# A change to a kernel

A Trainium2 kernel in raw Bass. Each change is traced through the code before it is run; then its result is given, and at the end why.

## The inputs

The reference program's inputs, by name, type and shape:

~~~text
x: float32 [3125, 128]
src: int32 [53125]
dst: int32 [53125]
edge_attr_32: float32 [53125, 32]
L0_gnn_W: float32 [128, 128]
L0_gnn_att: float32 [256]
L0_gnn_bias: float32 [128]
L1_gnn_Wq: float32 [128, 128]
L1_gnn_bq: float32 [128]
L1_gnn_Wk: float32 [128, 128]
L1_gnn_bk: float32 [128]
L1_gnn_Wv: float32 [128, 128]
L1_gnn_bv: float32 [128]
L1_gnn_We: float32 [32, 8]
L1_gnn_be: float32 [8]
L1_gnn_Wo: float32 [128, 128]
L1_gnn_bo: float32 [128]
L1_gnn_gamma: float32 [128]
L1_gnn_beta: float32 [128]
~~~

## The kernel

This version passes the check below. Parts that the changes do not touch are left out, as marked.

~~~python
from contextlib import ExitStack
import concourse.bass as bass
from concourse import mybir
F32 = mybir.dt.float32
BF16 = mybir.dt.bfloat16
I32 = mybir.dt.int32
ALU = mybir.AluOpType
ACT = mybir.ActivationFunctionType
AX = mybir.AxisListType
NODES, EDGES, F, ED, H = 3125, 53125, 128, 32, 8
DH = F // H
P = 128
BN = 125
BLOCKS = NODES // BN
TILES = -(-EDGES // P)
FULL = EDGES // P
REST = EDGES - FULL * P
GV = P // H
GROUPS = -(-(TILES + BLOCKS - 1) // GV)
VISITS = GROUPS * GV
USED = TILES + BLOCKS - 1
LASTQ = -(-(USED - (GROUPS - 1) * GV) // (P // 32))
QUARTERS = 4 * (GROUPS - 1) + LASTQ
SUMMED = QUARTERS * 4
UNROLL = 3
QV = 4
# ... lines 27 to 29 left out
SLOT = DH + 2
W0 = F + H
W1 = 2 * F
ROW = 2 * P + 2
ATTR_C = 16
AG = -(-TILES // ATTR_C)
# ... lines 36 to 39 left out
CHUNKS = [(s, min(3, BLOCKS - s)) for s in range(0, BLOCKS, 3)]
PAIRS = -(-BLOCKS // 2)
FOURS = -(-BLOCKS // 4)
NORM_CHUNKS = 3
KV_BEHIND = 3
# ... lines 45 to 50 left out
def gnn_kernel(nc, x, src, dst, edge_attr, w0, att, bias0, wq, bq, wk, bk, wv, bv, we, be, wo, bo, gamma,
# ... lines 52 to 55 left out
    def sem(name):
        return ctx.enter_context(nc.semaphore(name))
    def wait(eng, s, value):
        if not isinstance(value, int) or value > 0:
            if isinstance(s, Signal):
                eng.wait_ge(s.s, s.base + value)
            else:
                eng.wait_ge(s, value)
    with ctx:
        edge_rows = nc.dram_tensor("edge_rows", (TILES + 1, ROW), I32, kind="Internal").ap()
        bias_rows = nc.dram_tensor("bias_rows", (TILES + 1, P * H), F32, kind="Internal").ap()
        attr_tail = nc.dram_tensor("attr_tail", (AG * ATTR_C, ED), F32, kind="Internal").ap()
        lid_rows = nc.dram_tensor("lid_rows", (VISITS, P), BF16, kind="Internal").ap()
        table0 = nc.dram_tensor("table0", (NODES, W0), F32, kind="Internal").ap()
        table1 = nc.dram_tensor("table1", (NODES, W1), F32, kind="Internal").ap()
        xs = sb("xs", [BN, BLOCKS, F])
        hn = sb("hn", [BN, BLOCKS, F])
        h0b = sb("h0b", [P, VISITS * H])
        h0 = h0b[0:BN, 0:BLOCKS * W0].rearrange("p (b f) -> p b f", f=W0)
        ebias = h0b[:, 0:VISITS * H].rearrange("p (v h) -> p v h", h=H)
        nd = sb("nd", [BN, BLOCKS, 2 * H])
        nd3 = sb("nd3", [BN, BLOCKS, 3, 2 * H], BF16)
        acc = sb("acc", [BN, BLOCKS, H * SLOT])
        qe = sb("qe", [P, VISITS * H])
        eb_nat = qe[:, 0:VISITS * H]
        q_sb = qe[0:BN, 0:BLOCKS * F].rearrange("p (b f) -> p b f", f=F)
        G = sb("G", [P, UNROLL, GV, W1])
        kv = G[0:BN, :, :, :].rearrange("p u v f -> p (u v f)")[:, 0:BLOCKS * W1].rearrange(
            "p (b f) -> p b f", f=W1)
        work = G[0:BN, :, :, :].rearrange("p u v f -> p (u v f)")[:, 0:BLOCKS * F].rearrange(
            "p (b f) -> p b f", f=F)
        work2 = G[0:BN, :, :, :].rearrange("p u v f -> p (u v f)")[:, BLOCKS * F:2 * BLOCKS * F].rearrange(
# ... lines 88 to 92 left out
        S = sb("S", [P, UNROLL, GV, BN])
# ... lines 94 to 97 left out
        prod = sb("prod", [P, UNROLL, QV * F])
        attr_in = prod
# ... lines 100 to 117 left out
        HT_all = S_flat[:, 0:BLOCKS * BN]
        dst_nat, before_, below, cuts, lid_v, cmpb, iota_i, lid_b_ = views(S_flat, 0, (
            (TILES // QV, (QV * P,), I32), (TILES // QV, (2 * (BLOCKS - 1), QV), F32), (TILES // QV, (2, BLOCKS - 1), F32),
            (VP, (7, BLOCKS - 1), F32), (VP, (VK, P), F32), (VP, (3 * VK, BLOCKS - 1), F32), (P, (P,), I32),
# ... lines 122 to 125 left out
        nst_, rows_f = views(PV[:, :, :, :].rearrange("p v h k -> p (v h k)"), 0, (
            (BN, (6, BLOCKS * H), F32), (VP, (VK, ROW), F32)))
        nst = nst_.rearrange("p k (b h) -> p k b h", h=H)
        pen = sb("pen", [P, GROUPS, P + 1], BF16)
# ... lines 130 to 132 left out
        first_lid = sb("first_lid", [H, GROUPS])
# ... lines 134 to 156 left out
        thr_row = sb("thr_row", [P, BLOCKS - 1])
        thr_i = sb("thr_i", [P, BLOCKS - 1], I32)
# ... lines 159 to 161 left out
        ones_b = sb("ones_b", [P, BN], BF16)
# ... lines 163 to 171 left out
        tidx = sb("tidx", [VP, VK], I32)
        chain_b = sb("chain_b", [VP, 2, VK, H])
        w0n = sb("w0n", [F, F])
        attc = sb("attc", [P, 2])
        attblk = sb("attblk", [P, 2 * H])
        WA = sb("WA", [P, F + 2 * H])
        Wqkv = sb("Wqkv", [P, 3 * F])
        Wo = sb("Wo", [P, F])
        WeBD = sb("WeBD", [P, QV, H])
        rowv = sb("rowv", [BN, 7, F])
        be_r = sb("be_r", [P, H])
        st = sb("st", [BN, 6, BLOCKS])
# ... lines 184 to 189 stand in the diff
        ms = bank[4:6]
        sT = bank[6]
        sm = bank[7]
        s_dst, s_w0, s_w, s_er, s_bz, s_acc0, s_eps = (sem(n) for n in (
            "dst_in", "first_weights_in", "weights_in", "edge_rows_out", "bias_pad_out", "sums_cleared", "eps_set"))
        s_x = [sem(f"x_in{k}") for k in range(len(X_PARTS))]
        s_tail = sem("attr_tail_out")
        s_r = sem("rows_of_weights_in")
        s_attr = [sem(f"attr_in{k}") for k in range(UNROLL)]
        s_rows = sem("rows_in")
        s_const = sem("constants")
        s_pool = sem("pool_done")
        s_v = sem("vector_done")
        s_fl, s_cuts = sem("tiles_below"), sem("tiles_below_summed")
        s_tidx, s_rowsf, s_vlid = sem("tile_index"), sem("rows_as_float"), sem("visit_ids")
        s_lidb, s_lidout = sem("row_ids"), sem("row_ids_out")
        s_lid = [sem(f"row_ids_in{u}") for u in range(UNROLL)]
        s_vt, s_vte = sem("visit_transposes"), sem("visit_copies")
        s_pent, s_pene = sem("pen_spread"), sem("pen_copied")
        s_penfree = sem("pen_bank_free")
        s_idx0 = sem("first_indices")
        s_watt, s_wps, s_wc = sem("att_blocks"), sem("weights_products"), sem("weights_ready")
        s_tab = [sem("table0_out"), sem("table1_out")]
# ... lines 213 to 218 stand in the diff
        LOOP_SEMS = dict(S_ready=QUARTERS, distances=QUARTERS, t_done=QUARTERS, st_ready=QUARTERS, expanded=QUARTERS, qk_done=0,
                         score_parts=GROUPS, scores_ready=GROUPS, es_ready=GROUPS, scoreT=GROUPS, esT_ready=GROUPS,
                         smax_ready=GROUPS, edge_scans=2 * GROUPS, rh_ready=GROUPS, hop1=GROUPS, x_done=GROUPS,
                         carry=GROUPS, u_done=GROUPS, hop2=GROUPS, cc_mul=GROUPS, cc_done=GROUPS, f_done=GROUPS,
                         m_done=GROUPS, dd_ready=2 * GROUPS, p_ready=GROUPS, ps_ready=GROUPS, pT=GROUPS, pcols=GROUPS,
                         pv_ready=QUARTERS, mm_done=SUMMED, acc_added=SUMMED, df=2 * GROUPS, r8_ready=GROUPS,
                         ohf_ready=GROUPS, al_mm=GROUPS, al_ready=GROUPS, rescaled=GROUPS,
                         pcur_ready=GROUPS, rows_added=BLOCKS)
        loop_sem = {k: sem(k) for k in LOOP_SEMS}
        class Layer:
            def __init__(self, n):
                self.sem = {k: sem(f"{k}_{n}") for k in NODE_SEMS} | loop_sem
# ... lines 231 to 233 left out
        L = [Layer(0), Layer(1)]
        s_gath = [[sem(f"gathered_{u}_{j}") for j in range(GV // QV)] for u in range(UNROLL)]
        a_T, a_Te, a_mm, a_out = sem("attrT_ps"), sem("attrT"), sem("bias_mm"), sem("bias_sb")
# ... lines 237 to 240 left out
        def quarters(g):
            return 0 if g < 0 or g >= GROUPS else LASTQ if g == GROUPS - 1 else 4
        def gathered(n, u, j, i):
            rounds = sum(j < quarters(g) for g in range(u, GROUPS, UNROLL))
            return 16 * QV * (i + 1 + n * rounds)
        def node_bank(k):
            return (ex + ms)[k % 4]
        def run_groups(step, behind=2):
            for g in range(GROUPS + behind):
                step(g, g % UNROLL, g // UNROLL, quarters(g), 0 < g <= GROUPS, quarters(g - 2))
        def has_attr(g, new):
            return new > 0 and not (isinstance(g, int) and g >= AG)
        def attr_done(q):
            return min(q + 1, AG) if isinstance(q, int) else q + 1
        @block.sync
        def _(sp):
            x_v = x.rearrange("(b p) f -> p b f", p=BN)
            def load_x(k):
                b0, b1 = CHUNKS[X_PARTS[k][0]][0], sum(CHUNKS[X_PARTS[k][1] - 1])
                for lo, hi in NODE_PARTS:
                    sp.dma_start(xs[lo:hi, b0:b1, :], x_v[lo:hi, b0:b1, :]).then_inc(s_x[k], 16)
# ... lines 262 to 270 left out
            def table_rows(n):
                b0, nb = CHUNKS[n]
                wait(sp, L[0]["feat_out"], n + 1)
                for lo, hi in NODE_PARTS:
                    sp.dma_start(table0_v[lo:hi, b0:b0 + nb, :], h0[lo:hi, b0:b0 + nb, :]).then_inc(s_tab[0], 16)
            for k, w in enumerate((wq, wk, wv)):
                sp.dma_start(Wqkv[:, F * k:F * k + F], w).then_inc(s_w, 16)
# ... lines 278 to 282 left out
            sp.dma_start(attr_tail[m:AG * ATTR_C, :], ones[0:AG * ATTR_C - m, 0:ED]).then_inc(s_tail, 16)
# ... lines 284 to 296 left out
            sp.wait_ge(s_penfree, -(-GROUPS // 3))
            def step(g, u, i, new, mid, old):
# ... lines 299 to 303 left out
                to = attr_in[:, u, :]
                for lo, hi in ((0, 112), (112, 127)):
                    sp.dma_start(to[lo:hi, :],
                                 bass.AP(tensor=edge_attr.tensor, offset=lo * TILES * ED + g * (ATTR_C * ED),
                                         ap=[[TILES * ED, hi - lo], [1, ATTR_C * ED]])).then_inc(s_attr[u], 16)
                sp.dma_start(to[127:128, :], bass.AP(tensor=attr_tail.tensor, offset=g * (ATTR_C * ED),
                                                     ap=[[ATTR_C * ED, 1], [1, ATTR_C * ED]])).then_inc(s_attr[u], 16)
            run_groups(step, behind=0)
            sp.wait_ge(a_out, AG)
# ... lines 313 to 315 left out
            for p in range(PAIRS):
                b = slice(2 * p, min(2 * p + 2, BLOCKS))
                wait(sp, s_kvb, p + 1)
                for lo, hi in NODE_PARTS:
                    sp.dma_start(table1_v[lo:hi, b, :], kv[lo:hi, b, :]).then_inc(s_tab[1], 16)
            out_v = out.rearrange("(b p) f -> p b f", p=BN)
            for n, (b0, nb) in enumerate(CHUNKS):
                sp.wait_ge(s_res, n + 1)
                for lo, hi in NODE_PARTS:
                    sp.dma_start(out_v[lo:hi, b0:b0 + nb, :], work[lo:hi, b0:b0 + nb, :]).then_inc(s_out, 16)
# ... lines 326 to 332 left out
        def _(pool):
            n = [0]
            Rep4 = Rep.rearrange("p r (v h) -> p r v h", h=H)
            def then(ins):
                n[0] += 1
                ins.then_inc(s_pool, 1)
                pool.wait_ge(s_pool, n[0])
            then(pool.memset(dst_nat[96:TILES // QV, :], NODES - 1))
            pool.memset(pad_i[0:1, 0, 0:P], 0).then_inc(s_pool, 1)
            pool.memset(pad_i[0:1, 0, P:P + 2], -1).then_inc(s_pool, 1)
            pool.memset(pad_i[0:1, 1, :], PAD_DST).then_inc(s_pool, 1)
            n[0] += 3
            then(pool.memset(ones[:, :], 1.0))
            pool.sem_inc(s_const, 1)
            pool.memset(ident[:, :], 0.0).then_inc(s_pool, 1)
            pool.memset(HselT[:, :, :], 0.0).then_inc(s_pool, 1)
            pool.memset(Rep, 0.0).then_inc(s_pool, 1)
            n[0] += 3
            then(pool.memset(E0[:, :], 0.0))
            pool.iota(iota_i[:, :], pattern=[[1, P]], base=0, channel_multiplier=0).then_inc(s_pool, 1)
            pool.iota(thr_i[:, :], pattern=[[BN, BLOCKS - 1]], base=BN, channel_multiplier=0).then_inc(s_pool, 1)
            pool.iota(vcol_i[:, :], pattern=[[VP, VK]], base=0, channel_multiplier=1).then_inc(s_pool, 1)
# ... lines 355 to 359 left out
            pool.sem_inc(s_const, 1)
# ... lines 361 to 364 left out
            for t, w, k in ((headmask, H, DH), (Vsel, GV, H)):
# ... lines 366 to 369 left out
            pool.sem_inc(s_const, 1)
# ... lines 371 to 375 left out
            for k, b in enumerate((bias0, bq, bk, bv, bo, gamma, beta)):
                pool.dma_start(rowv[:, k, :], b.rearrange("(a f) -> a f", a=1).to_broadcast([BN, F])).then_inc(s_r, 16)
            pool.dma_start(be_r[:, :], be.rearrange("(a f) -> a f", a=1).to_broadcast([P, H])).then_inc(s_r, 16)
            pool.wait_ge(s_v, 1)
# ... lines 380 to 411 left out
            def gathers(n, table, w):
                s = L[n]
                for g in range(GROUPS):
                    u = g % UNROLL
                    for j in range(quarters(g)):
                        if n == 1 and g == UNROLL - 1 and j == 0:
                            pool.wait_ge(s_ebt, VK * H)
                        wait(pool, s["pv_ready"], 4 * (g - UNROLL) + j + 1)
                        for v in range(QV * j, QV * j + QV):
                            pace(n, g, v)
                            pool.indirect_dma_start(
                                G[:, u, v, 0:w], None, table,
                                bass.IndirectOffsetOnAxis(ap=idx_all[:, g * GV + v:g * GV + v + 1], axis=0)
                            ).then_inc(s_gath[u][j], 16)
            pool.wait_ge(s_idx0, 1)
            pool.wait_ge(s_tab[0], 32 * len(CHUNKS))
            gathers(0, table0, W0)
            pool.wait_ge(s_ebout, 16)
            pool.wait_ge(s_bz, 16)
            wait(pool, L[0]["pv_ready"], 4 * (GROUPS - 1))
# ... lines 432 to 441 stand in the diff
            for k in range(2):
                act.dma_start(attc[:, k:k + 1], att.rearrange("(t p a) -> t p a", p=P, a=1)[k]).then_inc(s_w0, 16)
            act.dma_start(edge_rows[0:FULL, 0:P], src[0:FULL * P].rearrange("(t c) -> t c", c=P)).then_inc(s_er, 16)
            act.dma_start(edge_rows[1:FULL, P:ROW],
                          bass.AP(tensor=dst.tensor, offset=P - 1, ap=[[P, FULL - 1], [1, P + 2]])).then_inc(s_er, 16)
            act.wait_ge(s_const, 1)
            act.dma_start(edge_rows[0:1, P + 1:ROW], dst[0:P + 1].rearrange("(a c) -> a c", a=1)).then_inc(s_er, 16)
            act.dma_start(edge_rows[FULL:FULL + 1, 0:REST], src[FULL * P:EDGES].rearrange("(a c) -> a c", a=1)).then_inc(s_er, 16)
            act.dma_start(edge_rows[FULL:FULL + 1, P:P + 1 + REST],
                         dst[FULL * P - 1:EDGES].rearrange("(a c) -> a c", a=1)).then_inc(s_er, 16)
            act.dma_start(edge_rows[0:1, P:P + 1], pad_i[0:1, 0, P:P + 1]).then_inc(s_er, 16)
            act.dma_start(edge_rows[FULL:FULL + 1, REST:P], pad_i[0:1, 0, 0:P - REST]).then_inc(s_er, 16)
            act.dma_start(edge_rows[FULL + 1:FULL + 2, 0:P], pad_i[0:1, 0, 0:P]).then_inc(s_er, 16)
# ... lines 455 to 459 left out
            act.activation(WA[:, 0:F], sm[:, 0:F], ACT.Copy).then_inc(s_wc, 1)
            act.activation(WA[:, F:F + 2 * H], sm[:, F:F + 2 * H], ACT.Copy).then_inc(s_wc, 1)
# ... lines 462 to 465 left out
            def normalised(s, c, to, source, func):
                wait(act, s["scales"], c + 1)
                b0, nb = CHUNKS[c]
                for b in range(b0, b0 + nb):
                    last = act.activation(to[:, b, :], source[:, b, :], func, bias=st[:, 1, b:b + 1], scale=st[:, 5, b:b + 1])
                last.then_inc(s.sem["hn"], 1)
            def features0(n):
                b0, nb = CHUNKS[n]
                wait(act, L[0]["feat"], n + 1)
                got = ex[n % 2][0:BN, 0:nb * (F + 2 * H)].rearrange("p (b f) -> p b f", b=nb)
                act.activation(h0[:, b0:b0 + nb, :], got[:, :, 0:W0], ACT.Copy).then_inc(L[0].sem["feat_out"], 1)
                act.activation(nd[:, b0:b0 + nb, 0:H], got[:, :, W0:W0 + H], ACT.Copy).then_inc(L[0].sem["feat_done"], 1)
            for k in range(len(CHUNKS) + 3):
                if k < len(CHUNKS):
                    spread(L[0], k)
                if 0 <= k - 1 < len(CHUNKS):
                    normalised(L[0], k - 1, hn, xs, ACT.Relu)
# ... lines 483 to 485 left out
            act.activation(idx_all[:, 0:VISITS], tp[0][:, 0:VISITS], ACT.Copy).then_inc(s_vte, 1)
            act.activation(lid[:, :], tp[1][:, 0:VISITS], ACT.Copy).then_inc(s_vte, 1)
            act.wait_ge(s_vte, 2)
            act.sem_inc(s_idx0, 1)
            act.wait_ge(s_vt, 3)
            for k, w in enumerate((H * SLOT, F, 3 * 2 * H)):
                act.activation(offs[k], ex[0][0:1, 0:VISITS], ACT.Copy, scale=float(w)).then_inc(s_vte, 1)
            act.wait_ge(s_vt, 4)
            for k in range(2):
                to = chain_pen[:, k, :].rearrange("p (g v) -> p g v", v=GV)
                act.activation(to[:, :, ::-1] if k else to, bank[4 + k][0:H, 0:VISITS].rearrange("p (g v) -> p g v", v=GV),
                               ACT.Copy, scale=BIG).then_inc(s_vte, 1)
            act.wait_ge(s_vt, 5)
            act.activation(first_lid[:, :], sm[0:H, 256:256 + GROUPS], ACT.Copy).then_inc(s_vte, 1)
            for c in range(-(-GROUPS // 3)):
                ng = min(3, GROUPS - 3 * c)
                act.wait_ge(s_pent, c + 1)
                wait(act, s_penfree, c - 1)
                act.activation(prod[:, c % 2, 0:ng * (P + 2)], ms[c % 2][:, 0:ng * (P + 2)], ACT.Copy,
                               scale=BIG).then_inc(s_pene, 1)
            def layer(n):
# ... lines 507 to 517 left out
                def evac(g, j):
                    wait(act, s["t_done"], 4 * g + j + 1)
                    wait(act, s["expanded"], 4 * (g - 1) + j + 1)
                    act.activation(ST[:, QV * j:QV * j + QV, :], tp[j % 2][0:BN, :].rearrange("p (v e) -> p v e", v=QV),
                                   ACT.Copy).then_inc(s.sem["st_ready"], 1)
                def step(g, u, i, new, mid, old):
# ... lines 524 to 526 left out
                    if mid and n == 0:
                        wait(act, s["scoreT"], q + 1)
                        wait(act, s["dd_ready"], 2 * q)
                        act.activation(esT[:, :], sT[:, P:2 * P], ACT.Copy).then_inc(s.sem["esT_ready"], 1)
# ... lines 531 to 547 left out
                    if n == 0 and mid and q < AG:
                        wait(act, a_mm, q + 1)
                        act.activation(eb_nat[:, bass.ds(q * (ATTR_C * H), ATTR_C * H)], sm[:, 256:256 + ATTR_C * H],
                                       ACT.Copy).then_inc(a_out, 1)
                    if new:
                        if n == 0 and has_attr(g, new):
                            wait(act, a_T, g + 1)
                            wait(act, a_mm, g)
                            act.activation(attrT[:, :], tp[0][:, :], ACT.Copy).then_inc(a_Te, 1)
# ... lines 557 to 560 left out
                    if new:
                        wait(act, s["m_done"], g - UNROLL + 1)
                        if n == 0:
                            wait(act, s["ps_ready"], g - UNROLL + 1)
                        act.activation(pcur[:, u, :], pen_f[:, bass.ds(g * (P + 1), P + 1)], ACT.Copy).then_inc(s.sem["pcur_ready"], 1)
                    if n and quarters(g + 1):
                        one_hot(g + 1, following, 1)
                    if mid:
                        wait(act, s["pT"], q + 1)
                        wait(act, s["mm_done"], GV * q)
                        act.activation(PV[:, :, :, DH:DH + k].rearrange("p v h k -> p (v h) k"),
                                       sT[:, 2 * P:(2 + k) * P].rearrange("p (k c) -> p c k", k=k), ACT.Copy).then_inc(s.sem["pcols"], 1)
                run_groups(step)
# ... lines 574 to 587 stand in the diff
            act.wait_ge(s_qmm, FOURS)
            layer(1)
            def msgs_transposed(n):
                act.wait_ge(s_fT, n + 1)
                wait(act, s_fo, n - 1)
                nb = CHUNKS[n][1]
                act.activation(HT[:, n % 2, 0:nb * BN], tp[n % 2][:, 0:nb * BN], ACT.Copy).then_inc(s_fTe, 1)
            for k in range(len(CHUNKS) + 3):
                if k < len(CHUNKS):
                    msgs_transposed(k)
                if 0 <= k - 2 < len(CHUNKS):
                    spread(F_, k - 2)
                if 0 <= k - 3:
                    normalised(F_, k - 3, work, hn, ACT.Identity)
        @block.tensor
        def _(pe):
# ... lines 604 to 606 left out
            pe.matmul(bank[2][0:VP, 0:2 * (BLOCKS - 1)], ones[0:t4, 0:VP], below[:, :, :].rearrange("p w b -> p (w b)"),
# ... lines 608 to 611 left out
            def transposes(s, n, b0, nb):
                wait(pe, s["hn"], n + 1)
                wait(pe, s["hT"], n - 1)
                for k in range(nb):
                    last = pe.transpose(tp[n % 2][:, k * BN:k * BN + BN], hn[:, b0 + k, :], ident[0:BN, 0:BN])
                last.then_inc(s.sem["hT_ps"], 1)
            wait(pe, s_wc, 2)
            def features(n):
# ... lines 620 to 625 left out
                last.then_inc(L[0].sem["feat"], 1)
            for n, (b0, nb) in enumerate(CHUNKS):
# ... lines 628 to 651 left out
            pe.matmul(sm[0:H, 256:256 + GROUPS], E0[:, :], lid[:, 0:VISITS:GV], start=True, stop=True).then_inc(s_vt, 1)
            pe.wait_ge(s_const, 3)
            pe.wait_ge(s_vte, 7)
            for c in range(-(-GROUPS // 3)):
                wait(pe, s_pene, c - 1)
                for g in range(3 * c, min(3 * c + 3, GROUPS)):
# ... lines 658 to 661 left out
            def layer(n):
# ... lines 663 to 665 left out
                def spread_ids(g, u, i, j):
# ... lines 667 to 671 left out
                    pe.matmul(tp[j % 2][0:BN, :], ones_b[32 * u:32 * u + 1, :], lid_ring[32 * u:32 * u + 1, j * QV * P:(j + 1) * QV * P],
# ... lines 673 to 679 left out
                def expand(g, j):
# ... lines 681 to 685 left out
                    for k in range(QV):
                        v = QV * j + k
                        off = pe.snap(regs[v], min_val=0, max_val=(BLOCKS - 1) * width)
# ... lines 689 to 705 left out
                def step(g, u, i, new, mid, old):
# ... lines 707 to 757 left out
                    if n == 0 and mid and q < AG:
# ... lines 759 to 763 left out
                        last.then_inc(a_mm, 1)
# ... lines 765 to 795 left out
                        if n == 0:
                            wait(pe, a_out, attr_done(q))
                        pe.matmul(sm[0:BN, 128:128 + H], OHF[:, :], R8[:, :], start=True, stop=True).then_inc(s.sem["al_mm"], 1)
                    if 2 * old > 7:
                        sums(g, u, 7)
                run_groups(step)
            pe.wait_ge(s_w, 16 * 4)
            pe.wait_ge(s_r, 16 * 12)
            wait(pe, L[0]["feat_done"], len(CHUNKS) + 1)
            layer(0)
            def keys_values(n):
                b0, nb = CHUNKS[n]
                wait(pe, L[1]["hT"], n + 1)
# ... lines 809 to 816 stand in the diff
                    keys_values(n - 1)
            keys_values(len(CHUNKS) - 1)
            for i in range(FOURS):
                wait(pe, s_kvb, max(p + 1 for p in range(PAIRS) if p % 4 == i % 4))
                wait(pe, s_q, i - 3)
                for b in range(4 * i, min(4 * i + 4, BLOCKS)):
                    last = pe.matmul(node_bank(i)[0:BN, (b % 4) * F:(b % 4 + 1) * F], HT_all[:, b * BN:b * BN + BN],
                                     Wqkv[:, 0:F], start=True, stop=True)
                last.then_inc(s_qmm, 1)
            wait(pe, L[1]["hT"], len(CHUNKS))
            pe.wait_ge(s_ebin, 16 * VK)
            for h in range(H):
                wait(pe, s_ebe, h - 1)
# ... lines 830 to 842 left out
            for n, (b0, nb) in enumerate(CHUNKS):
# ... lines 844 to 852 left out
        def _(ve):
            n_v = [0]
            def then(ins):
                n_v[0] += 1
                ins.then_inc(s_v, 1)
                ve.wait_ge(s_v, n_v[0])
            regs = [ve.alloc_register(f"ve_off{k}") for k in range(GV)]
            ve.memset(WeBD[:, :, :], 0.0).then_inc(s_v, 1)
            ve.memset(D[:, :, :, :], LOW).then_inc(s_v, 1)
            n_v[0] += 2
            ve.memset(eps[:, :], 1e-5).then_inc(s_eps, 1)
            nb_ = BLOCKS - 1
            t4 = TILES // QV
            ve.wait_ge(s_const, 2)
            ve.tensor_copy(thr_row[:, :], thr_i[:, :]).then_inc(s_v, 1)
            n_v[0] += 1
            ve.memset(ones_b[:, :], 1.0).then_inc(s_v, 1)
            n_v[0] += 1
# ... lines 871 to 873 left out
            then(ve.tensor_tensor(before_.rearrange("p (w b) k -> p w b k", w=2),
                                  FL[:, :, :].unsqueeze(2).to_broadcast([t4, 2, nb_, QV]),
                                  thr_row[0:t4, :].unsqueeze(1).unsqueeze(3).to_broadcast([t4, 2, nb_, QV]), ALU.is_lt))
            ve.tensor_reduce(below.rearrange("p w b -> p (w b)"), before_, AX.X, ALU.add).then_inc(s_fl, 1)
            ve.tensor_scalar(vstat[:, 0, :], vcol[:, :], FAR, None, op0=ALU.subtract).then_inc(s_v, 1)
            ve.memset(cuts[:, 6, :], 0.0).then_inc(s_v, 1)
            ve.tensor_copy(iota_n[:, :], iota_i[:, :]).then_inc(s_v, 1)
            n_v[0] += 3
            ve.wait_ge(s_v, n_v[0])
# ... lines 883 to 885 left out
            then(ve.tensor_tensor(inside, first_in, last_in, ALU.subtract))
            then(ve.tensor_tensor_scan(rank, cuts[:, 6, :], inside, 0.0, ALU.add, ALU.add))
            then(ve.scalar_tensor_tensor(tile, inside, -FAR, last_in, op0=ALU.mult, op1=ALU.add))
            then(ve.tensor_tensor(visit, tile, rank, ALU.add))
            def visits_by_cut(to, limit, cut, op):
                then(ve.tensor_tensor(cmpb[:, VK * to:VK * to + VK, :], cut.unsqueeze(1).to_broadcast([VP, VK, nb_]),
                                      limit.unsqueeze(2).to_broadcast([VP, VK, nb_]), op))
            visits_by_cut(0, vstat[:, 0, :], visit, ALU.is_le)
            then(ve.tensor_reduce(vstat[:, 1, :], cmpb[:, 0:VK, :], AX.X, ALU.add))
            then(ve.tensor_tensor(vstat[:, 2, :], vcol[:, :], vstat[:, 1, :], ALU.subtract))
# ... lines 896 to 898 left out
            for k in range(2):
                ve.tensor_scalar(attblk[:, k * H:k * H + H], headmask[:, :], attc[:, k:k + 1], None, op0=ALU.mult).then_inc(s_v, 1)
            n_v[0] += 2
            ve.wait_ge(s_v, n_v[0])
            ve.sem_inc(s_watt, 1)
# ... lines 904 to 918 left out
            def shifts(s, c):
                wait(ve, s["inverse"], c + 1)
                b0, nb = CHUNKS[c]
                ve.scalar_tensor_tensor(st[:, 1, b0:b0 + nb], mv[:, b0:b0 + nb, 0], -1.0, st[:, 5, b0:b0 + nb],
                                        op0=ALU.mult, op1=ALU.mult).then_inc(s.sem["scales"], 1)
            def transposed0(n):
                wait(ve, L[0]["hT_ps"], n + 1)
                wait(ve, L[0]["feat"], n - 1)
                nb = CHUNKS[n][1]
                ve.tensor_copy(HT[:, n % 2, 0:nb * BN], tp[n % 2][:, 0:nb * BN]).then_inc(L[0].sem["hT"], 1)
            def visit_blocks():
                then(ve.tensor_scalar(vstat[:, 3, :], vstat[:, 2, :], float(TILES), None, op0=ALU.min))
                then(ve.tensor_scalar(vstat[:, 4, :], vstat[:, 3, :], FAR, None, op0=ALU.subtract))
                visits_by_cut(1, vstat[:, 3, :], first_in, ALU.is_le)
                visits_by_cut(2, vstat[:, 4, :], tile, ALU.is_lt)
                ve.tensor_reduce(vstat[:, 5, :], cmpb[:, VK:2 * VK, :], AX.X, ALU.add).then_inc(s_v, 1)
                n_v[0] += 1
                then(ve.tensor_reduce(vstat[:, 6, :], cmpb[:, 2 * VK:3 * VK, :], AX.X, ALU.add))
                then(ve.tensor_tensor(vstat[:, 1, :], vstat[:, 1, :], vstat[:, 5, :], ALU.add))
                then(ve.tensor_tensor(vstat[:, 1, :], vstat[:, 1, :], vstat[:, 6, :], ALU.subtract))
                then(ve.tensor_scalar(vstat[:, 5, :], vstat[:, 1, :], float(BLOCKS - 1), None, op0=ALU.min))
                then(ve.tensor_scalar(vstat[:, 6, :], vstat[:, 5, :], float(BN), None, op0=ALU.mult))
            def visit_rows():
# ... lines 942 to 944 left out
                ve.tensor_tensor(vstat[:, 7, :], rows_f[:, :, P], rows_f[:, :, 2 * P], ALU.subtract).then_inc(s_v, 1)
                ve.tensor_tensor(vstat[:, 8, :], rows_f[:, :, P + 1], rows_f[:, :, 2 * P + 1], ALU.subtract).then_inc(s_v, 1)
                n_v[0] += 2
                then(ve.tensor_tensor(lid_v[:, :, :], rows_f[:, :, P + 1:2 * P + 1],
                                      vstat[:, 6, :].unsqueeze(2).to_broadcast([VP, VK, P]), ALU.subtract))
                then(ve.tensor_copy(chain_b[:, :, :, :].rearrange("p m k h -> p (m k) h"),
                                    vstat[:, 7:9, :].rearrange("p m k -> p (m k)").unsqueeze(2).to_broadcast([VP, 2 * VK, H])))
                ve.sem_inc(s_vlid, 1)
                ve.tensor_copy(lid_b, lid_v[:, :, :]).then_inc(s_lidb, 1)
            for k in range(len(CHUNKS) + 2):
                if k < len(CHUNKS):
                    for part, (c0, c1) in enumerate(X_PARTS):
                        if k == c0:
                            ve.wait_ge(s_x[part], 32)
                    halves_of(L[0], k, xs)
# ... lines 960 to 972 left out
            then(ve.tensor_tensor(nst[:, 0, :, :], h0[:, :, F:W0], nd[:, :, 0:H], ALU.add))
            ve.scalar_tensor_tensor(nd[:, :, H:2 * H], nst[:, 0, :, :], SLOPE, nst[:, 0, :, :], op0=ALU.mult,
                                    op1=ALU.max).then_inc(s_v, 1)
            n_v[0] += 1
            ve.wait_ge(s_v, n_v[0])
            then(ve.tensor_copy(nd3[:, :, 0, :], nd[:, :, :]))
            then(ve.tensor_tensor(nd[:, :, :], nd[:, :, :], nd3[:, :, 0, :], ALU.subtract))
            then(ve.tensor_copy(nd3[:, :, 1, :], nd[:, :, :]))
            then(ve.tensor_tensor(nd[:, :, :], nd[:, :, :], nd3[:, :, 1, :], ALU.subtract))
            ve.tensor_copy(nd3[:, :, 2, :], nd[:, :, :]).then_inc(L[0].sem["feat_done"], 1)
            ve.wait_ge(s_w, 16 * 4)
            ve.wait_ge(s_r, 16 * 12)
            ve.tensor_reduce(Hsel[:, :], ident[:, :].rearrange("p (v h) -> p h v", h=H), AX.X, ALU.add).then_inc(s_v, 1)
            ve.tensor_scalar(Wqkv[:, 0:F], Wqkv[:, 0:F], DH ** -0.5, None, op0=ALU.mult).then_inc(s_v, 1)
            n_v[0] += 2
            then(ve.tensor_scalar(rowv[:, 1, :], rowv[:, 1, :], DH ** -0.5, None, op0=ALU.mult))
            for c in range(-(-GROUPS // 3)):
                ng = min(3, GROUPS - 3 * c)
                ve.wait_ge(s_pene, c + 1)
                d = prod[:, c % 2, 0:ng * (P + 2)].rearrange("p (g e) -> p g e", g=ng)
                ve.tensor_tensor(pen[:, 3 * c:3 * c + ng, :], d[:, :, 0:P + 1], d[:, :, 1:P + 2], ALU.subtract).then_inc(s_penfree, 1)
# ... lines 994 to 999 stand in the diff
                acc_f = acc[:, :, :].rearrange("p b f -> p (b f)")
                def step(g, u, i, new, mid, old):
                    q, r = g - 1, g - 2
                    uq, ur = (u + 2) % UNROLL, (u + 1) % UNROLL
                    score = sT[:, 0:P] if n else smax[:, :]
                    p0 = pcur[:, uq, 0:P]
                    p1 = pcur[:, uq, 1:P + 1]
                    d, e = D[:, uq, :, :], D[:, u, :, :]
                    off = []
                    def load_offsets(k):
                        if old:
                            half = regs[k * GV // 2:(k + 1) * GV // 2]
                            ve.load(half, offs[0][:, bass.ds(r * GV + k * (GV // 2), GV // 2)])
                            off.extend(ve.snap(x, min_val=0, max_val=(BLOCKS - 1) * H * SLOT) for x in half)
# ... lines 1014 to 1021 left out
                    def qk_product(j):
# ... lines 1023 to 1027 left out
                        ve.tensor_tensor(prod[:, j % 2, :].rearrange("p (v f) -> p v f", v=QV),
                                         ex[j % 2][:, :].rearrange("p (v f) -> p v f", v=QV),
                                         G[:, u, QV * j:QV * j + QV, 0:F], ALU.mult).then_inc(s.sem["qk_done"], 1)
                    def qk_sum(j):
# ... lines 1032 to 1035 left out
                        ve.tensor_reduce(raw[:, QV * j:QV * j + QV, :].rearrange("p v h -> p (v h)"),
                                         prod[:, j % 2, :].rearrange("p (c d) -> p c d", d=DH), AX.X,
# ... lines 1038 to 1049 left out
                    def add_rows():
                        if not mid or (isinstance(g, int) and q >= BLOCKS):
                            return
                        for to, row in ((xs, 0),) if n == 0 else ((hn, 4), (xs, 6)):
                            block = to[:, :, :].rearrange("p b f -> p (b f)")[:, bass.ds(q * F, F)]
                            ve.tensor_tensor(block, block, rowv[:, row, :], ALU.add).then_inc(s.sem["rows_added"], 1)
# ... lines 1056 to 1064 left out
                    def scores():
# ... lines 1066 to 1069 left out
                        if n == 0:
                            ve.scalar_tensor_tensor(sc[:, :, :], raw[:, :, :], SLOPE, raw[:, :, :], op0=ALU.mult,
# ... lines 1072 to 1094 left out
                    def edge_maxima():
# ... lines 1096 to 1099 left out
                        ve.tensor_tensor(RH[:, :, :], Vsel[:, :].unsqueeze(1).to_broadcast([P, 2, GV]),
                                         FR[:, :, P - 1:P].to_broadcast([P, 2, GV]), ALU.mult).then_inc(s.sem["rh_ready"], 1)
# ... lines 1102 to 1116 left out
                    def outer_maxima():
# ... lines 1118 to 1121 left out
                        ve.tensor_tensor(CCM[:, :, :], sm[:, 64:64 + 2 * GV].rearrange("p (k v) -> p k v", k=2),
                                         Vsel[:, :].unsqueeze(1).to_broadcast([P, 2, GV]), ALU.mult).then_inc(s.sem["cc_mul"], 1)
# ... lines 1124 to 1143 left out
                    def differences():
# ... lines 1145 to 1148 left out
                        if n == 0:
                            ve.tensor_tensor(DD[:, 1, :], esT[:, :], MM[:, :], ALU.subtract).then_inc(s.sem["dd_ready"], 1)
                        ve.tensor_tensor(DD[:, 0, :], sT[:, 0:P], MM[:, :], ALU.subtract).then_inc(s.sem["dd_ready"], 1)
                        wait(ve, s["al_mm"], q)
                        wait(ve, s["r8_ready"], q)
                        ve.tensor_tensor(DF[:, 0:1], CC[0:H, 0:1], MM[0:H, 0:1], ALU.subtract).then_inc(s.sem["df"], 1)
# ... lines 1155 to 1160 left out
                    def shrink_heads():
# ... lines 1162 to 1165 left out
                        ve.tensor_scalar(R8[:, :], ident[0:H, 0:H], DF[:, 1:2], None, op0=ALU.mult).then_inc(s.sem["r8_ready"], 1)
                    def loop_weights():
# ... lines 1168 to 1171 left out
                        ve.scalar_tensor_tensor(PS[:, :], p0, 0.0, EP[:, 1, :], op0=ALU.is_lt, op1=ALU.mult).then_inc(s.sem["ps_ready"], 1)
                    def weigh(j):
# ... lines 1174 to 1179 left out
                        ve.tensor_tensor(PV[:, QV * j:QV * j + QV, :, 0:DH], rows,
                                         PV[:, QV * j:QV * j + QV, :, DH:DH + 1].to_broadcast([P, QV, H, DH]), ALU.mult).then_inc(s.sem["pv_ready"], 1)
                    def rescale():
                        if not old:
                            return
                        wait(ve, s["al_ready"], r + 1)
                        wait(ve, s["acc_added"], GV * r)
                        a = acc_f[:, bass.ds(off[0], H * SLOT)].rearrange("p (h k) -> p h k", h=H)
                        ve.tensor_tensor(a, a, AL[:, :].unsqueeze(2).to_broadcast([BN, H, SLOT]), ALU.mult).then_inc(s.sem["rescaled"], 1)
                    def add(v):
                        if v >= old * QV:
                            return
                        if v == 0:
                            wait(ve, s["rescaled"], r + 1)
                        if v % 2 == 0:
                            wait(ve, s["mm_done"], GV * r + v + 2)
                        wait(ve, s["acc_added"], GV * r + v)
# ... lines 1197 to 1202 stand in the diff
                    node_rows(1)
                    load_offsets(1)
                    loop_max()
                    weigh(1)
                    edge_scans()
                    rescale()
                    edge_maxima()
                    node_rows(2)
                    add(0)
                    visit_scans()
                    add(1)
                    carry()
                    node_rows(3)
# ... lines 1216 to 1253 left out
                wait(ve, s["acc_added"], SUMMED)
            layer(0)
            accs = acc[:, :, :].rearrange("p b (h k) -> p b h k", h=H)
            lsum, pself = accs[:, :, :, DH], accs[:, :, :, DH + 1]
            def flat(t):
                return t.rearrange("p b (h d) -> p b h d", d=DH)
            accm = accs[:, :, :, 0:DH]
            def part_of(k):
                last = CHUNKS[min(k + NORM_CHUNKS, len(CHUNKS)) - 1]
                return slice(CHUNKS[k][0], last[0] + last[1])
            def loop_norms(b):
                then(ve.tensor_tensor(nst[:, 0, b, :], lsum[:, b, :], pself[:, b, :], ALU.add))
# ... lines 1266 to 1271 stand in the diff
            wait(ve, L[0]["rows_added"], BLOCKS)
            def residuals(c):
# ... lines 1274 to 1295 stand in the diff
                if k < len(CHUNKS):
# ... lines 1297 to 1307 stand in the diff
                ve.wait_ge(s_qmm, i + 1)
                ve.tensor_tensor(q_sb[:, 4 * i:4 * i + nb, :], node_bank(i)[0:BN, 0:nb * F].rearrange("p (b f) -> p b f", b=nb),
                                 rowv[:, 1, :].unsqueeze(1).to_broadcast([BN, nb, F]), ALU.add).then_inc(s_q, 1)
            ve.wait_ge(s_q, FOURS)
            then(ve.memset(D[:, :, :, :], LOW))
            wait(ve, L[1]["hT"], len(CHUNKS))
            ve.wait_ge(s_acc0, 2)
            ve.wait_ge(s_ebe, H)
            layer(1)
            wait(ve, L[1]["rows_added"], 2 * BLOCKS)
            def messages(c):
                b0, nb = CHUNKS[c]
                b = slice(b0, b0 + nb)
                if c % NORM_CHUNKS == 0:
                    p = part_of(c)
                    then(ve.tensor_scalar(nst[:, 0, p, :], lsum[:, p, :], 1e-8, None, op0=ALU.add))
                    then(ve.reciprocal(nst[:, 1, p, :], nst[:, 0, p, :]))
                ve.tensor_tensor(flat(work2[:, b, :]), accm[:, b, :, :], nst[:, 1, b, :].unsqueeze(3).to_broadcast([BN, nb, H, DH]),
                                 ALU.mult).then_inc(s_fin_on, 1)
            def outcome(c):
                b0, nb = CHUNKS[c]
                b = slice(b0, b0 + nb)
# ... lines 1330 to 1337 stand in the diff
                if 0 <= k - 2 < len(CHUNKS):
                    b0, nb = CHUNKS[k - 2]
                    ve.wait_ge(s_fo, k - 1)
                    ve.tensor_tensor(hn[:, b0:b0 + nb, :], ex[k % 2][0:BN, 0:nb * F].rearrange("p (b f) -> p b f", b=nb),
                                     hn[:, b0:b0 + nb, :], ALU.add).then_inc(s_fh, 1)
                    ve.wait_ge(s_fh, k - 1)
                    halves_of(F_, k - 2, hn)
                if 0 <= k - 3 < len(CHUNKS):
                    inverses(F_, k - 3)
                if 0 <= k - 2 < len(CHUNKS):
                    moments(F_, k - 2)
                if 0 <= k - 3 < len(CHUNKS):
                    shifts(F_, k - 3)
# ... lines 1351 to 1356 left out
def kernel(**inputs):
# ... lines 1358 to 1367 left out
    for i, (shape, dtype) in enumerate(_OUTS):
# ... lines 1369 to 1374 left out
~~~

## The check

Each version is built for the chip and then run in the instruction-level simulator with its race detector on. The run must end, and the outputs must be finite and agree with the reference within bounds. A version can fail by a data race, a semaphore race, a deadlock, NaN or inf, wrong values, a read of memory that it has not written, or a refusal by the build. The simulator fills memory that was never written with NaN and refuses most reads of bytes that still belong to an earlier tile.

## Change 1, to the kernel above

~~~diff
--- before.py
+++ after.py
@@ -184,6 +184,9 @@
         halves = sb("halves", [BN, BLOCKS, 6])
         mv = sb("mv", [BN, BLOCKS, 2])
         eps = sb("eps", [BN, 2])
+        bias3 = prod[0:96, 2, 0:F].bitcast(BF16)
+        bias_hi = prod[0:96, 0, 0:F].bitcast(BF16)
+        bias_rest = prod[0:96, 1, 0:W1]
         bank = [ctx.enter_context(nc.psum_tensor(f"bank{i}", [P, 512], F32)) for i in range(8)]
         tp = bank[0:2]
         ex = bank[2:4]
@@ -213,6 +216,8 @@
         s_ebout, s_ebin, s_ebt, s_ebe = sem("bias_rows_out"), sem("bias_rows_in"), sem("bias_transposed"), sem("bias_copied")
         s_ebfin = sem("bias_complete")
         s_out = sem("out_written")
+        s_norms, s_loops = sem("loop_norms"), sem("loop_terms")
+        s_bias3 = sem("bias_parts")
         s_kvb, s_qmm, s_q, s_gain, s_res = (sem(n) for n in (
             "keys_values_complete", "queries_projected", "queries_complete", "gain_applied", "result"))
         NODE_SEMS = ("halves", "xc", "std", "inverse", "scales", "hn", "hT_ps", "hT", "feat", "feat_out", "feat_done")
@@ -432,10 +437,20 @@
             for k in range(VK):
                 pool.indirect_dma_start(bias_v[:, k, :, :].rearrange("p e h -> p (e h)"), None, bias_rows,
                                         bass.IndirectOffsetOnAxis(ap=tidx[:, k:k + 1], axis=0)).then_inc(s_ebin, 16)
+            for c, (b0, nb) in enumerate(CHUNKS):
+                b = slice(b0, b0 + nb)
+                pool.wait_ge(s_norms, c // NORM_CHUNKS + 1)
+                pool.tensor_tensor(hn[:, b, :].rearrange("p b (h d) -> p b h d", d=DH),
+                                   h0[:, b, 0:F].rearrange("p b (h d) -> p b h d", d=DH),
+                                   nst[:, 2, b, :].unsqueeze(3).to_broadcast([BN, nb, H, DH]), ALU.mult).then_inc(s_loops, 1)
             wait(pool, L[1]["halves"], len(CHUNKS))
             pool.memset(acc[:, :, :], 0.0).then_inc(s_acc0, 1)
             pool.wait_ge(s_tab[1], 32 * PAIRS)
             gathers(1, table1, W1)
+            for c, (b0, nb) in enumerate(CHUNKS):
+                b = slice(b0, b0 + nb)
+                pool.wait_ge(s_gain, c + 1)
+                pool.tensor_tensor(work[:, b, :], work[:, b, :], xs[:, b, :], ALU.add).then_inc(s_res, 1)
         @block.scalar
         def _(act):
             act.dma_start(w0n[:, :], w0).then_inc(s_w0, 16)
@@ -574,14 +589,25 @@
             act.wait_ge(s_penfree, -(-GROUPS // 3))
             act.wait_ge(s_lidout, 16)
             layer(0)
-            for k in range(len(CHUNKS) + 1):
+            def keys_values(p):
+                nb = min(2, BLOCKS - 2 * p)
+                wait(act, L[1]["feat"], 2 * p + nb)
+                act.activation(kv[:, 2 * p:2 * p + nb, :], node_bank(p)[0:BN, 0:nb * 2 * F].rearrange("p (b f) -> p b f", b=nb),
+                               ACT.Copy).then_inc(s_kvb, 1)
+            copied = 0
+            for k in range(len(CHUNKS) + KV_BEHIND):
                 if k < len(CHUNKS):
                     spread(L[1], k)
-                if k:
+                if 0 < k <= len(CHUNKS):
                     normalised(L[1], k - 1, hn, xs, ACT.Relu)
                     b0, nb = CHUNKS[k - 1]
                     wait(act, L[1]["hT_ps"], k)
                     act.activation(HT_all[:, b0 * BN:(b0 + nb) * BN], tp[(k - 1) % 2][:, 0:nb * BN], ACT.Copy).then_inc(L[1].sem["hT"], 1)
+                if 0 <= k - KV_BEHIND:
+                    ready = sum(CHUNKS[k - KV_BEHIND])
+                    while 2 * copied < ready and (2 * copied + 2 <= ready or ready == BLOCKS):
+                        keys_values(copied)
+                        copied += 1
             for h in range(H):
                 act.wait_ge(s_ebt, VK * (h + 1))
                 act.activation(ebias[:, :, h], tp[h % 2][:, 0:VISITS], ACT.Identity, bias=be_r[:, h:h + 1]).then_inc(s_ebe, 1)
@@ -809,8 +835,10 @@
                 for b in range(b0, b0 + nb):
                     if b % 2 == 0:
                         wait(pe, s_kvb, b // 2 - 3)
-                    pe.matmul(node_bank(b // 2)[0:BN, (b % 2) * 2 * F:(b % 2 + 1) * 2 * F], HT_all[:, b * BN:b * BN + BN],
-                              Wqkv[:, F:3 * F], start=True, stop=True).then_inc(L[1].sem["feat"], 1)
+                    to = node_bank(b // 2)[0:BN, (b % 2) * 2 * F:(b % 2 + 1) * 2 * F]
+                    pe.matmul(to, HT_all[:, b * BN:b * BN + BN], Wqkv[:, F:3 * F], start=True, stop=False)
+                    pe.matmul(to, ones_b[0:96, :], bias3[:, :], start=False, stop=True).then_inc(L[1].sem["feat"], 1)
+            pe.wait_ge(s_bias3, 1)
             for n, (b0, nb) in enumerate(CHUNKS):
                 transposes(L[1], n, b0, nb)
                 if n:
@@ -994,6 +1022,19 @@
             ve.wait_ge(s_penfree, -(-GROUPS // 3))
             ve.wait_ge(s_vte, 8)
             ve.wait_ge(s_bz, 16)
+            def bias_parts():
+                kv_rows = rowv[0:96, 2:4, :].rearrange("p k f -> p (k f)")
+                wait(ve, a_mm, AG)
+                then(ve.memset(bias3, 0.0))
+                then(ve.tensor_copy(bias_hi, kv_rows))
+                ve.tensor_copy(bias3[0:1, :], bias_hi[0:1, :]).then_inc(s_v, 1)
+                n_v[0] += 1
+                then(ve.tensor_tensor(bias_rest, kv_rows, bias_hi, ALU.subtract))
+                then(ve.tensor_copy(bias_hi, bias_rest))
+                ve.tensor_copy(bias3[32:33, :], bias_hi[32:33, :]).then_inc(s_v, 1)
+                n_v[0] += 1
+                then(ve.tensor_tensor(bias_rest, bias_rest, bias_hi, ALU.subtract))
+                ve.tensor_copy(bias3[64:65, :], bias_rest[64:65, :]).then_inc(s_bias3, 1)
             def layer(n):
                 s = L[n]
                 k = 2 - n
@@ -1197,6 +1238,8 @@
                         a = acc_f[:, bass.ds(off[v], H * SLOT)]
                         o = ms[v % 4 // 2][0:BN, (v % 2) * 256:(v % 2) * 256 + H * SLOT]
                         ve.tensor_tensor(a, a, o, ALU.add).then_inc(s.sem["acc_added"], 1)
+                    if n == 0 and g == GROUPS + 1:
+                        bias_parts()
                     node_rows(0)
                     load_offsets(0)
                     weigh(0)
@@ -1266,6 +1309,8 @@
                 ve.scalar_tensor_tensor(nst[:, 2, b, :], nst[:, 0, b, :], 0.0, pself[:, b, :], op0=ALU.is_equal,
                                         op1=ALU.add).then_inc(s_v, 1)
                 n_v[0] += 1
+                ve.wait_ge(s_v, n_v[0])
+                ve.sem_inc(s_norms, 1)
                 then(ve.scalar_tensor_tensor(nst[:, 3, b, :], nst[:, 0, b, :], 0.0, nst[:, 0, b, :], op0=ALU.is_equal,
                                              op1=ALU.add))
                 then(ve.reciprocal(nst[:, 4, b, :], nst[:, 3, b, :]))
@@ -1274,22 +1319,17 @@
                 b0, nb = CHUNKS[c]
                 b = slice(b0, b0 + nb)
                 wide = [BN, nb, H, DH]
-                then(ve.tensor_tensor(flat(hn[:, b, :]), flat(h0[:, b, 0:F]), nst[:, 2, b, :].unsqueeze(3).to_broadcast(wide), ALU.mult))
+                ve.wait_ge(s_loops, c + 1)
                 then(ve.tensor_tensor(flat(hn[:, b, :]), flat(hn[:, b, :]), accm[:, b, :, :], ALU.add))
                 then(ve.tensor_tensor(flat(hn[:, b, :]), flat(hn[:, b, :]), nst[:, 4, b, :].unsqueeze(3).to_broadcast(wide), ALU.mult))
                 then(ve.tensor_tensor(xs[:, b, :], hn[:, b, :], xs[:, b, :], ALU.add))
-            def keys_values(p):
-                nb = min(2, BLOCKS - 2 * p)
-                wait(ve, L[1]["feat"], 2 * p + nb)
-                ve.tensor_tensor(kv[:, 2 * p:2 * p + nb, :], node_bank(p)[0:BN, 0:nb * 2 * F].rearrange("p (b f) -> p b f", b=nb),
-                                 rowv[:, 2:4, :].rearrange("p k f -> p (k f)").unsqueeze(1).to_broadcast([BN, nb, 2 * F]),
-                                 ALU.add).then_inc(s_kvb, 1)
-            copied = 0
-            for k in range(len(CHUNKS) + KV_BEHIND):
+            for k in range(len(CHUNKS) + 1):
+                if k == 0:
+                    loop_norms(part_of(0))
                 if k < len(CHUNKS):
-                    if k % NORM_CHUNKS == 0:
-                        loop_norms(part_of(k))
                     residuals(k)
+                    if k % NORM_CHUNKS == 1 and k + 2 < len(CHUNKS):
+                        loop_norms(part_of(k + 2))
                     halves_of(L[1], k, xs)
                 if 0 <= k - 1 < len(CHUNKS):
                     inverses(L[1], k - 1)
@@ -1297,11 +1337,6 @@
                     moments(L[1], k)
                 if 0 <= k - 1 < len(CHUNKS):
                     shifts(L[1], k - 1)
-                if 0 <= k - KV_BEHIND:
-                    ready = sum(CHUNKS[k - KV_BEHIND])
-                    while 2 * copied < ready and (2 * copied + 2 <= ready or ready == BLOCKS):
-                        keys_values(copied)
-                        copied += 1
             ve.wait_ge(s_ebout, 16)
             for i in range(FOURS):
                 nb = min(4, BLOCKS - 4 * i)
@@ -1330,8 +1365,6 @@
                 wait(ve, F_["hn"], c + 1)
                 ve.tensor_tensor(work[:, b, :], work[:, b, :], rowv[:, 5, :].unsqueeze(1).to_broadcast([BN, nb, F]),
                                  ALU.mult).then_inc(s_gain, 1)
-                ve.wait_ge(s_gain, c + 1)
-                ve.tensor_tensor(work[:, b, :], work[:, b, :], xs[:, b, :], ALU.add).then_inc(s_res, 1)
             for k in range(len(CHUNKS) + 4):
                 if k < len(CHUNKS):
                     messages(k)
~~~

### Trace

1. Hunks in order.
   - Views: `bias3`, `bias_hi` and `bias_rest` on `prod` slots 2, 0 and 1.
   - Semaphores: `s_norms`, `s_loops`, `s_bias3`.
   - Pool: writes `hn` from `h0` and `nst`; after `gathers(1)` adds `xs` into `work` and increments `s_res`.
   - Scalar: `keys_values` copies `node_bank` into `kv` (`s_kvb`); its loop lengthens.
   - Tensor: a second matmul per block adds the bias; new wait on `s_bias3`.
   - Vector: `bias_parts`, called in layer 0 at `g == GROUPS + 1`; `s_norms` increment in `loop_norms`; a wait on `s_loops` replaces the multiply; `keys_values` removed; `loop_norms` prefetched; the final add removed.

2. Sizes. TILES = 416, BLOCKS = 25, GROUPS = 28, VISITS = 448, AG = 26, LASTQ = 2, nine CHUNKS (eight of 3, one of 1), PAIRS = 13. `prod` is [128, 3, 512] fp32. `prod[0:96, 2, 0:128]` viewed as bf16 gives [96, 256], and `bias_rest` is [96, 256] fp32, so the shapes agree and no SBUF is added.

3. Are `prod` slots free when `bias_parts` runs? Layer 0 uses `prod` as `attr_in`; groups 23, 24 and 25 are the last in slots 2, 0 and 1. `wait(ve, a_mm, AG)` needs 26 increments, and PE gives the last with q = 25, g = 26. Those products consume `attrT`, copied from transposes PE issued earlier, and the Trainium skill on TensorE says matmuls complete in program order. So every `attr_in` read is over, and the loads before it too. `LOOP_SEMS` gives `qk_done=0` in layer 0, so no product is written there then. The Vector step g = 29 waits for PE step 26, which is behind it, so no cycle arises.

4. Order inside `bias_parts`. The memset waits; `bias_hi` is written and waited; the copy to row 0 increments `s_v` with `n_v[0] += 1`; the following `then` subtract waits for a total that covers both. Only after that is `bias_hi` overwritten. Rows 32 and 64 follow the same pattern, and the last copy increments `s_bias3`, after every earlier `bias3` write was waited for. `kv_rows` holds the broadcast biases on every partition, loaded under `ve.wait_ge(s_r, 16 * 12)`. Both inputs of each subtract start in partition 0. Rows 0, 32 and 64 then hold three bf16 parts of the bias, other rows hold zero.

5. The matmul: `ones_b[0:96, :]` [96, 125] bf16 against `bias3` [96, 256] bf16 into [125, 256]. Summing over 96 partitions gives part0 + part1 + part2, about 24 bits of bias. The second has `start=False`, directly after the `start=True` of the same columns, so the bits are set and it adds. The odd block's `start=True` clears bits of the whole bank, but the even block's group has already closed, and data stays. `feat` now counts the closing matmul, 25 in all.

6. Does anything overwrite `bias3` before PE uses it? Layer 1 writes `prod[:, j % 2, :]`, slots 0 and 1 only; slot 2 is left. PE waits `s_bias3` before the loop, and Vector gives it during layer 0.

7. Scalar against PE, can they lock? At iteration k Scalar waits `hT_ps` k, which PE reaches after its `keys_values(k-3)`. That needs `s_kvb` up to b//2 − 3. For k = 5, chunk 2 is blocks 6–8, requiring `s_kvb` ≥ 1; Scalar at k = 4 had ready = 6 and copied 3 pairs. At k = 9, chunk 6 is blocks 18–20, requiring 7; at k = 8 ready was 18, so 9 pairs are done. At k = 11 ready = 25 and pair 12 waits `feat` 25, given by PE's final `keys_values(8)`, which needs `hT` 9 from k = 9. No cycle. Bank reuse: pair p waits `s_kvb` p − 3, which means pair p − 4 has been copied out.

8. `kv` overlays `G`. Vector's layer 0 reads of `G` formerly preceded its own `kv` writes in the same stream. Now the path is `acc_added` SUMMED, residuals, `scales`, Scalar `hn`, PE `feat`, Scalar copy: ordered. Afterwards sync stores after `s_kvb`, and gathers wait `32 * PAIRS` on `s_tab[1]`. Biases are in PSUM, so a plain Copy is right.

9. Pool's `hn` product. `s_norms` rises three times: at k = 0 (chunks 0–2), k = 1 (3–5), k = 4 (6–8). At k = 7, k + 2 = 9 stops it. Pool asks c//3 + 1, at most 3. Chunk 3 is requested by residuals at k = 3, after the k = 1 prefetch. Before `s_norms` Vector waits for `nst[:, 2]`; later `loop_norms` write other `b` columns. Pool gets there after `s_ebout`, `s_bz`, layer 0 `pv_ready` and the `bias_v` gathers, all printed, none needing Vector after layer 0. No deadlock.

10. `h0` shares `h0b` with `ebias`. Could Scalar's `ebias` write overtake Pool's read? Scalar writes it after `normalised(L[1], 8, ...)`, which follows `scales`, residuals(8) and `s_loops` 9. Closed. `nst` lives in `PV`; layer 1's PV writes are behind the same chain. Scalar's own writes to `hn` chunk c come after Vector consumed it. Pool's `acc` memset still follows `halves` 9, after every `accm` read.

11. Operand legality on Pool: both inputs and the output are fp32 SBUF, partitions plus three dims, as Vector had. No PSUM operand is involved. Each core serves its own 16 partitions and consecutive chunks are disjoint, so the Trainium skill's GPSIMD warning about reading another core's output has no case here.

12. Final add. Vector's wait on `s_gain` c + 1 was removed with the add; Pool now makes it. `xs` was finished under `wait(ve, L[1]["rows_added"], 2 * BLOCKS)`. Nine increments of `s_res` feed sync's nine waits. Pool arrives once layer 1's gathers have issued, and these do not depend on the output stage. Lines 1351–1356 are not printed and are not guessed at.

13. Queries: Vector now reaches them without evacuating `kv`. PE guards each bank by `s_kvb` for all pairs with p % 4 == i % 4, so Scalar's reads precede the overwrite. Vector reads only after `s_qmm`.

14. Weighing. No fault was met. The riskiest new access is the write into `prod` while attribute loads had been using it, closed by `wait(ve, a_mm, AG)`; next is Pool's read of `h0`, closed by `ve.wait_ge(s_loops, c + 1)`. The remaining doubt lies in unprinted aliases of `prod` (lines 100 to 117). The forecast is a pass.

Verdict before the run: it passes the check (chance of passing: 84 in 100).

### Result

The version passed the check. It also gave the right result on a Trainium2 chip.

## Why change 1 passed

A near version failed with a data race:

~~~text
RaceCondition: Serialization hazard (Pool instruction with Q7 core 2 reading SBUF partitions 32-47 then Pool instruction with Q7 core 0 reading SBUF partitions 32-47): the earlier instruction completes at semaphore $216 >= 640 and engine Pool has only waited for $216 >= 576 when the current instruction issues; two Q7 cores both reading, or both writing, the same 16 SBUF partitions at the same time can corrupt data and hang the Pool engine (seen on trn2 hardware). Make the Pool engine wait for the earlier instruction's completion before it issues the current one.
Earlier instruction:
[cut]
~~~

From that version to this one:

~~~diff
--- before.py
+++ after.py
@@ -434,16 +434,4 @@
             pool.wait_ge(s_ebout, 16)
             pool.wait_ge(s_bz, 16)
-            kv_rows = rowv[0:96, 2:4, :].rearrange("p k f -> p (k f)")
-            then(pool.memset(bias3[:, :], 0.0))
-            then(pool.tensor_copy(bias_hi, kv_rows))
-            pool.tensor_copy(bias3[0:1, :], bias_hi[0:1, :]).then_inc(s_pool, 1)
-            n[0] += 1
-            then(pool.tensor_tensor(bias_rest, kv_rows, bias_hi, ALU.subtract))
-            then(pool.tensor_copy(bias_hi, bias_rest))
-            pool.tensor_copy(bias3[32:33, :], bias_hi[32:33, :]).then_inc(s_pool, 1)
-            n[0] += 1
-            then(pool.tensor_tensor(bias_rest, bias_rest, bias_hi, ALU.subtract))
-            then(pool.tensor_copy(bias3[64:65, :], bias_rest[64:65, :]))
-            pool.sem_inc(s_bias3, 1)
             wait(pool, L[0]["pv_ready"], 4 * (GROUPS - 1))
             for k in range(VK):
@@ -1035,4 +1023,17 @@
             ve.wait_ge(s_vte, 8)
             ve.wait_ge(s_bz, 16)
+            def bias_parts():
+                kv_rows = rowv[0:96, 2:4, :].rearrange("p k f -> p (k f)")
+                wait(ve, a_mm, AG)
+                then(ve.memset(bias3, 0.0))
+                then(ve.tensor_copy(bias_hi, kv_rows))
+                ve.tensor_copy(bias3[0:1, :], bias_hi[0:1, :]).then_inc(s_v, 1)
+                n_v[0] += 1
+                then(ve.tensor_tensor(bias_rest, kv_rows, bias_hi, ALU.subtract))
+                then(ve.tensor_copy(bias_hi, bias_rest))
+                ve.tensor_copy(bias3[32:33, :], bias_hi[32:33, :]).then_inc(s_v, 1)
+                n_v[0] += 1
+                then(ve.tensor_tensor(bias_rest, bias_rest, bias_hi, ALU.subtract))
+                ve.tensor_copy(bias3[64:65, :], bias_rest[64:65, :]).then_inc(s_bias3, 1)
             def layer(n):
                 s = L[n]
@@ -1238,4 +1239,6 @@
                         o = ms[v % 4 // 2][0:BN, (v % 2) * 256:(v % 2) * 256 + H * SLOT]
                         ve.tensor_tensor(a, a, o, ALU.add).then_inc(s.sem["acc_added"], 1)
+                    if n == 0 and g == GROUPS + 1:
+                        bias_parts()
                     node_rows(0)
                     load_offsets(0)
~~~

The near version ran the bias split on Pool, and it failed there. Pool ran `pool.tensor_copy(bias3[32:33, :], bias_hi[32:33, :])` after layer 0's gathers. Pool's cores are counted from the operand's start partition, so core 0 reads partitions 32-47 there. An operand starting at partition 0, such as a gather's `idx_all[:, ...]`, gives those partitions to core 2.

The message names exactly that pair of cores, but its instruction text is cut. Its semaphore values point, likely, to a gather: `16 * QV * (i + 1 + n * rounds)` with QV = 4, n = 0, i = 9 gives 640, which is group 27 in slot 0. The 576 already waited for is group 24. The later instruction is the row 32 copy: among the lines that the diff takes off Pool, only its operands start at partition 32. Waits on `s_pool` order the split's own steps but not that gather's completion.

The deciding rule comes from the message: two Q7 cores must not read the same 16 partitions at once without a completion wait between.

This version computes the split in `bias_parts` with `ve.` instructions; it is called at `g == GROUPS + 1` and begins with `wait(ve, a_mm, AG)`. Pool's added `pool.tensor_tensor` instructions use `hn[:, b, :]`, `h0`, `nst`, `work` and `xs`, all starting at partition 0, so the core map agrees with the gathers. The simulator passed and the chip result was right.

The trace in hindsight. The forecast was right. Steps 3, 4 and 6 decided it for the split itself: a_mm reaching 26 orders the attribute reads before the `prod` writes, and slot 2 stays untouched until PE has used it. Step 11 came nearest to the near version's fault, but it tested only reads of another core's output and did not check the operands' start partitions. All of Pool's new operands start at 0, which is the missing reason. Step 3 assumed that the unprinted transposes are the readers of `attr_in`, and step 14 left unprinted aliases of `prod` open; the passing run shows no race or wrong value from either.

To carry over. When partition-offset work is put on Pool after gathers, compare the start partitions of its operands with those of Pool instructions not yet waited for, since cores are counted from the start partition.
